# A change to a kernel

A Trainium2 kernel in raw Bass. Each change is traced through the code before it is run; then its result is given, and at the end why.

## The inputs

From the reference program:

~~~python
kernel_name = 'mk_perceiver_d1_seqx_r2_0fbcc1'
~~~

The reference program's inputs, by name, type and shape:

~~~text
x: float32 [1, 256, 512]
ctx_1024: float32 [1, 25088, 512]
L0_xattn_Wk: float32 [512, 512]
L0_xattn_Wv: float32 [512, 512]
L0_xattn_bv: float32 [512]
L0_xattn_Wq: float32 [512, 512]
L0_xattn_bq: float32 [512]
L0_xattn_Wo: float32 [512, 512]
L0_xattn_bo: float32 [512]
L0_attn_W1: float32 [512, 512]
L0_attn_W2: float32 [512, 512]
L0_attn_bias: float32 [512]
L0_attn_embeddings_table: float32 [21, 512]
L0_ffn_router_w: float32 [8, 512]
L0_ffn_expert_bias: float32 [8]
L0_ffn_w1: float32 [8, 1024, 512]
L0_ffn_w3: float32 [8, 1024, 512]
L0_ffn_w2: float32 [8, 512, 1024]
L0_ffn_sw1: float32 [2, 1024, 512]
L0_ffn_sw3: float32 [2, 1024, 512]
L0_ffn_sw2: float32 [2, 512, 1024]
~~~

## The kernel

This version passes the check below. Parts that the changes do not touch are left out, as marked.

~~~python
from contextlib import ExitStack
import math
import concourse.bass as bass
from concourse import mybir
P = 128
F32 = mybir.dt.float32
F16 = mybir.dt.float16
U32 = mybir.dt.uint32
ALU = mybir.AluOpType
ACT = mybir.ActivationFunctionType
AX = mybir.AxisListType
D = 512
DC = D // P
TOK = 256
TB = TOK // P
KEYS = 25088
KT = 7
GK = KT * P
NG = KEYS // GK
HALF = GK // 2
PAIRS = 4
TAPS = 21
NE = 8
NS = 2
NX = NS + NE
ND = NS + 3
NC = NX - ND
HID = 1024
HB = HID // P
HH = HID // 2
PIECE = 2048
PIECES = 3 * 4096 // PIECE
RAW = 3
SC = 1.0 / math.sqrt(D)
LN_P = 12 * math.log(2.0)
WSC = 64.0
EPS = 1e-5
def need(eng, sem, count):
    if not (isinstance(count, int) and count <= 0):
        eng.wait_ge(sem, count)
def perceiver_kernel(nc, x, ctx_nat, ctx_t, wmats, bq, bv, bo, bias, table, router, ebias, wexp, out):
    with ExitStack() as keep:
        def sb(name, shape, dt, stack=keep):
            return stack.enter_context(nc.sbuf_tensor(name, shape, dt))
        def sem(name):
            return keep.enter_context(nc.semaphore(name))
        ident = sb("ident", [P, P], F32)
        x_sb = sb("x_sb", [P, TB, D], F32)
        x1 = sb("x1", [P, TB, D], F32)
        acc = sb("acc", [P, TB, D], F32)
        bo_b = sb("bo_b", [P, D], F32)
        bias_b = sb("bias_b", [P, D], F32)
        ebias_b = sb("ebias_b", [P, NE], F32)
        bq_sb = sb("bq_sb", [P, DC], F32)
        bv_sb = sb("bv_sb", [P, DC], F32)
        table_sb = sb("table_sb", [P, DC, TAPS], F32)
        router_sb = sb("router_sb", [P, DC, NE], F32)
        stats = sb("stats", [P, TB, 6], F32)
        mv = sb("mv", [P, TB, 2], F32)
        var_e = sb("var_e", [P, TB], F32)
        std = sb("std", [P, TB], F32)
        rstd = sb("rstd", [P, TB], F32)
# ... lines 63 to 69 left out
        rden = sb("rden", [P, TB], F32)
# ... lines 71 to 94 left out
        wts = sb("wts", [P, 4, DC, D], F32, old)
# ... lines 96 to 100 left out
        xgh = sb("xgh", [P, DC, P], F16)
        xgl = sb("xgl", [P, DC, P], F16)
# ... lines 103 to 110 left out
        att = ExitStack()
# ... lines 112 to 119 left out
        pTl = sb("pTl", [P, KT, TOK], F16, att)
        qTh = sb("qTh", [P, DC, TOK], F16, att)
        qTl = sb("qTl", [P, DC, TOK], F16, att)
        att.close()
        wraw = sb("wraw", [P, RAW, PIECE], F32)
        wh = sb("wh", [P, 2, PIECES, PIECE], F16)
        wl = sb("wl", [P, 2, PIECES, PIECE], F16)
        t1 = sb("t1", [P, DC, TOK], F32)
        t2 = sb("t2", [P, DC, TOK], F32)
        xpad = sb("xpad", [P, DC, TAPS - 1 + TOK], F32)
        macc = sb("macc", [P, TB, D], F32)
        xTh = sb("xTh", [P, DC, TOK], F16)
        xTl = sb("xTl", [P, DC, TOK], F16)
        sil = sb("sil", [P, 2, TOK], F32)
        hf = sb("hf", [P, 2, TOK], F32)
        hh = sb("hh", [P, 4, TOK], F16)
        hl = sb("hl", [P, 4, TOK], F16)
        xn = prob[:, :, 0:D]
        xnT = rawN[:, 1, 0:2, :].rearrange("p a (b t) -> p (a b) t", t=TOK)
        qpT = rawN[:, 1, 2:4, :].rearrange("p a (b t) -> p (a b) t", t=TOK)
        ps = keep.enter_context(nc.psum_tensor("ps", [P, 8, 512], F32))
        psS = ps[:, 0:4, :]
        psT = ps[:, 4:6, :]
        psO = ps[:, 6:8, :]
        def cols(bank):
            return ps[:, bank:bank + 2, :].rearrange("p a (b t) -> p (a b) t", t=TOK)
        def w13(t, par, m):
# ... lines 147 to 149 left out
        s_x = sem("s_x")
        s_wqk = sem("s_wqk")
        s_small = sem("s_small")
# ... lines 153 to 156 left out
        s_ident = sem("s_ident")
        s_iota = sem("s_iota")
        s_init = sem("s_init")
        s_ln = sem("s_ln")
        s_std = sem("s_std")
        s_pe = sem("s_pe")
        s_ev = sem("s_ev")
        s_qh = sem("s_qh")
        s_ql = sem("s_ql")
        s_hiT = sem("s_hiT")
        s_loT = sem("s_loT")
# ... lines 168 to 178 left out
        s_PV = sem("s_PV")
        s_acc = sem("s_acc")
        s_den = sem("s_den")
        s_mid = sem("s_mid")
        s_zt = sem("s_zt")
        s_zero = sem("s_zero")
        s_gap = sem("s_gap")
# ... lines 186 to 196 left out
        s_xg = sem("s_xg")
        s_xgh = sem("s_xgh")
        s_xgl = sem("s_xgl")
# ... lines 200 to 211 left out
        s_wlo = sem("s_wlo")
# ... lines 213 to 221 left out
        PAIR_TILES = [(0, 2), (2, 4), (4, 6), (6, 7)]
# ... lines 223 to 225 left out
        def _(sp):
# ... lines 227 to 234 left out
            def load_t(g, slot):
                sp.dma_start(rawT[:, slot], ctx_t[g]).then_inc(s_rawT[slot], 16)
            def load_n(g, slot):
                sp.dma_start(rawN[:, slot], ctx_nat[g]).then_inc(s_rawN[slot], 16)
            def split_t(count):
                sp.wait_ge(s_hiT, 4 * count)
                sp.wait_ge(s_loT, 4 * count)
            def split_n(count):
                sp.wait_ge(s_hiN, 4 * count)
                sp.wait_ge(s_loN, 4 * count)
            load_t(0, 0)
            load_n(0, 0)
            load_t(1, 1)
            split_t(1)
            load_t(2, 0)
            sp.wait_ge(s_qh, 1)
            sp.wait_ge(s_ql, 1)
            load_n(1, 1)
            split_t(2)
            load_t(3, 1)
            split_n(1)
            load_n(2, 0)
            for m in range(2):
                sp.dma_start(wts[:, m], wmats[2 + m]).then_inc(s_wvo, 16)
            for m in range(2):
                sp.dma_start(wts[:, 2 + m], wmats[4 + m]).then_inc(s_w12, 16)
# ... lines 261 to 293 left out
        def _(pool):
            nc.gpsimd.memset(ident[:], 0.0).then_inc(s_ident, 1)
            pool.wait_ge(s_ident, 1)
            nc.gpsimd.affine_select(out=ident[:], in_=ident[:], compare_op=ALU.not_equal, fill=1.0, base=0,
                                    pattern=[[-1, P]], channel_multiplier=1).then_inc(s_ident, 1)
            nc.gpsimd.iota(iota8[:], pattern=[[1, NE]], base=0, channel_multiplier=0,
                           allow_small_or_imprecise_dtypes=True).then_inc(s_iota, 1)
            nc.gpsimd.memset(comb[:, :, 0:NS], 1.0 / (WSC * WSC)).then_inc(s_iota, 1)
            nc.gpsimd.iota(iota_s[:], pattern=[[1, P]], base=0, channel_multiplier=0,
                           allow_small_or_imprecise_dtypes=True).then_inc(s_iota, 1)
            nc.gpsimd.memset(ones16[:], 1.0).then_inc(s_iota, 1)
            pool.wait_ge(s_iota, 4)
            nc.gpsimd.affine_select(out=before16[:], in_=ones16[:], compare_op=ALU.is_gt, fill=0.0, base=0,
                                    pattern=[[1, P]], channel_multiplier=-1).then_inc(s_iota, 1)
            pool.wait_ge(s_ident, 2)
            nc.gpsimd.tensor_copy(ident16[:], ident[:]).then_inc(s_iota, 1)
        @block.scalar
        def _(act):
            def root(n):
                act.wait_ge(s_ln, 6 * n + 4)
                nc.scalar.activation(std[:], var_e[:], ACT.Sqrt).then_inc(s_std, 1)
            def hi_t(g, par, c):
                nc.scalar.activation(cTh[:, par, c], rawT[:, par, c], ACT.Copy).then_inc(s_hiT, 1)
            def hi_n(par, j):
                a, b = PAIR_TILES[j]
                nc.scalar.activation(cNh[:, par, a:b], rawN[:, par, a:b], ACT.Copy).then_inc(s_hiN, 1)
            def landed(sems, g, par):
                act.wait_ge(sems[par], (g - par) * 8 + 16)
            def softmax(n, par):
                act.wait_ge(s_ref, 2 * n + 2)
# ... lines 324 to 330 left out
            def prob_hi(g, j):
                a, b = PAIR_TILES[j]
                act.wait_ge(s_T, PAIRS * g + j + 1)
                nc.scalar.activation(pTh[:, a:b], psT[:, j % 2, 0:(b - a) * TOK].rearrange("p (a t) -> p a t", t=TOK),
                                     ACT.Copy).then_inc(s_pth, 1)
            root(0)
            landed(s_rawT, 0, 0)
            for c in range(DC):
                hi_t(0, 0, c)
            act.wait_ge(s_pe, 3)
            nc.scalar.activation(qTh[:], cols(4), ACT.Copy).then_inc(s_qh, 1)
            landed(s_rawN, 0, 0)
            for j in range(PAIRS):
                hi_n(0, j)
# ... lines 345 to 348 left out
            def step(g, par, more_t=True, more=True):
                need(act, s_PV, 2 * g)
                for j in (0, 1):
                    prob_hi(g, j)
                if more_t:
                    landed(s_rawT, g + 2, par)
                    act.wait_ge(s_S, 2 * g + 2)
                    for c in range(DC):
                        hi_t(g + 2, par, c)
                for j in (2, 3):
                    prob_hi(g, j)
                if more:
                    landed(s_rawN, g + 1, 1 - par)
                    for j in (0, 1):
                        hi_n(1 - par, j)
                    softmax(g + 1, 1 - par)
                    for j in (2, 3):
                        hi_n(1 - par, j)
# ... lines 367 to 372 left out
            step(NG - 1, 1, more_t=False, more=False)
            def split_hi(e, par, k):
                act.wait_ge(s_wraw[k % RAW], 32 * e + 16 * (k // RAW) + 16)
                nc.scalar.activation(wh[:, par, k], wraw[:, k % RAW], ACT.Copy, scale=WSC).then_inc(s_whi, 1)
            act.wait_ge(s_PV, 2 * NG)
            for k in range(4):
                split_hi(0, 0, k)
            act.wait_ge(s_pe, 5)
            for c in range(DC):
                nc.scalar.activation(t2[:, c], cols(2)[:, c], ACT.Identity, bias=bv_sb[:, c:c + 1]).then_inc(s_zt, 1)
            root(1)
            for k in range(4, PIECES):
                split_hi(0, 0, k)
            root(2)
            act.wait_ge(s_pe, 10)
            nc.scalar.activation(xTh[:], cols(0), ACT.Copy).then_inc(s_qh, 1)
            def silu(i, slot):
                act.wait_ge(s_H, i + 1)
                need(act, s_h, i - 1)
                nc.scalar.activation(sil[:, slot % 2], ps[:, slot, 0:TOK], ACT.Silu, scale=1.0 / WSC).then_inc(s_sil, 1)
            def hidden_hi(i, slot):
                act.wait_ge(s_h, i + 1)
                need(act, s_h2, i - 3)
                nc.scalar.activation(hh[:, slot], hf[:, slot % 2], ACT.Copy).then_inc(s_hh, 1)
            def expert(e, par):
                for b in range(HB):
                    i = HB * e + b
                    silu(i, b % 4)
                    if (e, b) == (0, 0):
                        act.wait_ge(s_gap, 1)
                        nc.scalar.activation(pr[:, :, 1:2], pr[:, :, 0:1], ACT.Exp).then_inc(s_gexp, 1)
                    if (e, b) == (0, 1):
                        nc.scalar.activation(xnh[:], acc[:], ACT.Copy).then_inc(s_xnh, 1)
                    if b >= 2:
                        if b == 2:
                            need(act, s_h2, HB * e)
                        split_hi(e + 1, 1 - par, b - 2)
                    hidden_hi(i, b % 4)
            for e in range(ND):
                expert(e, e % 2)
            def gathered_hi(r, bank):
                act.wait_ge(s_xg, r + 1)
                nc.scalar.activation(xgh[:], ps[:, bank, :].rearrange("p (c t) -> p c t", t=P), ACT.Copy)\
                    .then_inc(s_xgh, 1)
            def gathered(r):
                e, par = ND + r, (ND + r) % 2
                def half(h):
                    act.wait_ge(s_c1, 2 * r + h + 1)
                    need(act, s_cp, 2 * (r - 1) + h + 1)
                    nc.scalar.activation(csil[:, h], ps[:, 2 * h, :], ACT.Silu, scale=1.0 / WSC).then_inc(s_csil, 1)
                def hidden(h):
                    act.wait_ge(s_cT, 2 * r + h + 1)
                    nc.scalar.activation(chh[:, 4 * h:4 * h + 4], ps[:, 4 + h, :].rearrange("p (c t) -> p c t", t=P),
                                         ACT.Copy).then_inc(s_chh, 1)
                def split(k):
                    if r < NC - 1:
                        split_hi(e + 1, 1 - par, k)
                if r == 0:
                    act.wait_ge(s_h2, HB * ND)
                else:
                    act.wait_ge(s_cY, r)
                split(0)
                split(1)
                half(0)
                split(2)
                hidden(0)
                split(3)
                half(1)
                split(4)
                hidden(1)
                if r < NC - 1:
                    gathered_hi(r + 1, 4)
                split(5)
                act.wait_ge(s_cY, r + 1)
                nc.scalar.activation(yh[:], ps[:, 6, :], ACT.Copy, scale=1.0 / WSC).then_inc(s_yh, 1)
            gathered_hi(0, 6)
            for r in range(NC):
                gathered(r)
        @block.vector
        def _(dve):
            V = nc.vector
            def norm(n, src, dst):
                for b in range(TB):
                    V.bn_stats(stats[:, b], src[:, b]).then_inc(s_ln, 1)
                dve.wait_ge(s_ln, 6 * n + 2)
                for b in range(TB):
                    last = V.bn_aggr(mv[:, b], stats[:, b])
                last.then_inc(s_ln, 1)
                dve.wait_ge(s_ln, 6 * n + 3)
                V.tensor_scalar(var_e[:], mv[:, :, 1], EPS, None, ALU.add).then_inc(s_ln, 1)
                dve.wait_ge(s_std, n + 1)
                V.reciprocal(rstd[:], std[:]).then_inc(s_ln, 1)
                dve.wait_ge(s_ln, 6 * n + 5)
                for b in range(TB):
                    last = V.tensor_scalar(dst[:, b], src[:, b], mv[:, b, 0:1], rstd[:, b:b + 1],
                                           ALU.subtract, ALU.mult)
                last.then_inc(s_ln, 1)
            def lo_t(g, par, c):
                dve.wait_ge(s_hiT, 4 * g + c + 1)
                V.tensor_tensor(cTl[:, par, c], rawT[:, par, c], cTh[:, par, c], ALU.subtract).then_inc(s_loT, 1)
            def lo_n(g, par, j):
                a, b = PAIR_TILES[j]
                dve.wait_ge(s_hiN, 4 * g + j + 1)
                V.tensor_tensor(cNl[:, par, a:b], rawN[:, par, a:b], cNh[:, par, a:b], ALU.subtract).then_inc(s_loN, 1)
            def reference_max(n, par):
                for b in range(TB):
# ... lines 479 to 490 left out
            def accumulate(g, par):
# ... lines 492 to 497 left out
                for b in range(TB):
                    dve.wait_ge(s_PV, 2 * g + b + 1)
                    V.scalar_tensor_tensor(acc[:, b], acc[:, b], alpha[:, par, b:b + 1], psO[:, b],
                                           ALU.mult, ALU.add).then_inc(s_acc, 1)
            V.memset(mx[:], -1e30).then_inc(s_init, 1)
            V.memset(den[:], 0.0).then_inc(s_init, 1)
            V.memset(acc[:], 0.0).then_inc(s_init, 1)
            dve.wait_ge(s_x, 16)
            norm(0, x_sb, xn)
            dve.wait_ge(s_pe, 1)
            V.tensor_copy(xnT, cols(4)).then_inc(s_ev, 1)
            dve.wait_ge(s_pe, 2)
            dve.wait_ge(s_small, 16 * 7)
            for c in range(DC):
                last = V.tensor_scalar(qpT[:, c], cols(6)[:, c], bq_sb[:, c:c + 1], None, ALU.add)
            last.then_inc(s_ev, 1)
            for c in range(DC):
                lo_t(0, 0, c)
            for b in range(TB):
                last = V.tensor_tensor(x1[:, b], x_sb[:, b], bo_b[:], ALU.add)
            last.then_inc(s_init, 1)
            dve.wait_ge(s_qh, 1)
            V.tensor_tensor(qTl[:], cols(4), qTh[:], ALU.subtract).then_inc(s_ql, 1)
            for j in range(PAIRS):
                lo_n(0, 0, j)
            dve.wait_ge(s_init, 3)
            reference_max(0, 0)
            for c in range(DC):
                lo_t(1, 1, c)
            def step(g, par, more_t=True, more=True):
                for j in (0, 1):
                    prob_lo(g, j)
                if more_t:
                    for c in (0, 1, 2):
                        lo_t(g + 2, par, c)
                for j in (2, 3):
                    prob_lo(g, j)
                if more_t:
                    lo_t(g + 2, par, 3)
                if more:
                    reference_max(g + 1, 1 - par)
                    for j in range(PAIRS):
                        lo_n(g + 1, 1 - par, j)
                accumulate(g, par)
# ... lines 542 to 547 left out
            step(NG - 1, 1, more_t=False, more=False)
            def split_lo(e, par, k):
                dve.wait_ge(s_whi, PIECES * e + k + 1)
                V.scalar_tensor_tensor(wl[:, par, k], wraw[:, k % RAW], WSC, wh[:, par, k],
                                       ALU.mult, ALU.subtract).then_inc(s_wlo, 1)
            steps = [0]
            def done(ins):
                steps[0] += 1
                ins.then_inc(s_mid, 1)
                dve.wait_ge(s_mid, steps[0])
            dve.wait_ge(s_den, 2 * NG)
            done(V.reciprocal(rden[:], den[:]))
            dve.wait_ge(s_acc, 2 * NG)
            for b in range(TB):
                last = V.tensor_scalar(acc[:, b], acc[:, b], rden[:, b:b + 1], None, ALU.mult)
            last.then_inc(s_ev, 1)
            done(V.memset(xpad[:, :, 0:TAPS - 1], 0.0))
            dve.wait_ge(s_pe, 4)
            V.tensor_copy(t1[:], cols(0)).then_inc(s_ev, 1)
            for k in range(4):
                split_lo(0, 0, k)
            dve.wait_ge(s_pe, 6)
            done(V.tensor_tensor(x1[:], x1[:], ps[:, 4:6, :], ALU.add))
            norm(1, x1, acc)
            dve.wait_ge(s_pe, 7)
            V.tensor_copy(xpad[:, :, TAPS - 1:], cols(0)).then_inc(s_ev, 1)
            dve.wait_ge(s_ev, 5)
            for j in range(1, TAPS):
                for c in range(DC):
                    src = xpad[:, c, TAPS - 1 - j:TAPS - 1 - j + TOK]
                    tap = table_sb[:, c, j:j + 1]
                    if j == 1:
                        last = V.tensor_scalar(t1[:, c], src, tap, None, ALU.mult)
                    else:
                        dve.wait_ge(s_zero, DC * (j - 2) + c + 1)
                        last = V.scalar_tensor_tensor(t1[:, c], src, tap, t1[:, c], ALU.mult, ALU.add)
                    last.then_inc(s_zero, 1)
            for b in range(TB):
                last = V.tensor_tensor(x1[:, b], x1[:, b], bias_b[:], ALU.add)
            done(last)
            for k in range(4, PIECES):
                split_lo(0, 0, k)
            dve.wait_ge(s_pe, 9)
            done(V.tensor_tensor(macc[:], x1[:], ps[:, 2:4, :], ALU.add))
            norm(2, macc, acc)
            dve.wait_ge(s_qh, 2)
            V.tensor_tensor(xTl[:], cols(0), xTh[:], ALU.subtract).then_inc(s_ql, 1)
            V.tensor_copy(t2[:], cols(0)).then_inc(s_ev, 1)
            def route_top():
                dve.wait_ge(s_pe, 11)
                for b in range(TB):
                    last = V.tensor_tensor(logits[:, b], ps[:, 6, NE * b:NE * b + NE], ebias_b[:], ALU.add)
                done(last)
# ... lines 601 to 651 left out
            def route_places_t():
                dve.wait_ge(s_placeT, 1)
                V.tensor_copy(placeT[:, 0:4], ps[:, 6, :].bitcast(F16).rearrange("p (r t) -> p r t", t=TOK))\
                    .then_inc(s_placed, 1)
                V.tensor_copy(placeT[:, 4], ps[:, 7, 0:TOK // 2].bitcast(F16)).then_inc(s_placed, 1)
            def rows_lo():
                dve.wait_ge(s_xnh, 1)
                V.tensor_tensor(xnl[:], acc[:], xnh[:], ALU.subtract).then_inc(s_xnl, 1)
            routing = {(0, 0): route_top, (0, 1): route_weights, (0, 2): rows_lo, (0, 5): route_order,
                       (0, 6): route_mine, (1, 4): route_places, (2, 4): route_places_t}
            def product(i, slot):
                dve.wait_ge(s_sil, i + 1)
# ... lines 664 to 683 left out
            def expert(e, par):
                for b in range(HB):
                    i = HB * e + b
                    if e > 0 and b == 2:
                        combine(e - 1)
                    product(i, b % 4)
                    if (e, b) in routing:
                        routing[e, b]()
                    if b >= 2:
                        split_lo(e + 1, 1 - par, b - 2)
                    hidden_lo(i, b % 4)
            for e in range(ND):
                expert(e, e % 2)
            def gathered_lo(r, bank):
                dve.wait_ge(s_xg, r + 1)
                V.tensor_copy(xgl[:], ps[:, bank, :].rearrange("p (c t) -> p c t", t=P)).then_inc(s_xgl, 1)
            def gathered(r):
                e, par = ND + r, (ND + r) % 2
                def half(h):
                    dve.wait_ge(s_csil, 2 * r + h + 1)
                    need(dve, s_cT, 2 * (r - 1) + h + 1)
                    V.tensor_tensor(ch[:, h], csil[:, h], ps[:, 2 * h + 1, :], ALU.mult).then_inc(s_cp, 1)
                def hidden(h):
                    dve.wait_ge(s_chh, 2 * r + h + 1)
                    V.tensor_tensor(chl[:, 4 * h:4 * h + 4], ps[:, 4 + h, :].rearrange("p (c t) -> p c t", t=P),
                                    chh[:, 4 * h:4 * h + 4], ALU.subtract).then_inc(s_chl, 1)
                def split(k):
                    if r < NC - 1:
                        split_lo(e + 1, 1 - par, k)
                if r == 0:
                    combine(ND - 1)
                split(0)
                split(1)
                half(0)
                if r > 0:
                    combine(e - 1)
                split(2)
                hidden(0)
                split(3)
                half(1)
                split(4)
                hidden(1)
                if r < NC - 1:
                    gathered_lo(r + 1, 7)
                split(5)
                dve.wait_ge(s_yh, r + 1)
                V.scalar_tensor_tensor(yl[:], ps[:, 6, :], 1.0 / WSC, yh[:], ALU.mult, ALU.subtract).then_inc(s_yl, 1)
            gathered_lo(0, 7)
            for r in range(NC):
                gathered(r)
            combine(NX - 1)
        @block.tensor
        def _(pe):
            mm = nc.tensor.matmul
            def transpose_rows(bank, src):
                for c in range(DC):
                    for b in range(TB):
                        last = nc.tensor.transpose(cols(bank)[:, c, b * P:(b + 1) * P], src[:, b, c * P:(c + 1) * P],
                                                   ident[:])
                last.then_inc(s_pe, 1)
            def project_t(bank, w, src):
                for o in range(DC):
                    for c in range(DC):
                        last = mm(cols(bank)[:, o], wts[:, w, c, o * P:(o + 1) * P], src[:, c],
                                  start=(c == 0), stop=(c == DC - 1))
                last.then_inc(s_pe, 1)
            def project(bank, w, src, first=True, final=True):
                for b in range(TB):
                    for c in range(DC):
                        last = mm(ps[:, bank + b, :], src(c, b), wts[:, w, c, :],
                                  start=(first and c == 0), stop=(final and c == DC - 1))
                last.then_inc(s_pe, 1)
            def scores(n, par, b):
                for c in range(DC):
                    for q, k in ((qTh, cTh), (qTh, cTl), (qTl, cTh)):
# ... lines 759 to 768 left out
                                                   prob[:, q, t * P:(t + 1) * P], ident[:])
                last.then_inc(s_T, 1)
            pe.wait_ge(s_ident, 2)
            pe.wait_ge(s_ln, 6)
            transpose_rows(4, xn)
            pe.wait_ge(s_ev, 1)
            pe.wait_ge(s_wqk, 32)
            project_t(6, 0, xnT)
            pe.wait_ge(s_ev, 2)
            project_t(4, 1, qpT)
            pe.wait_ge(s_qh, 1)
            pe.wait_ge(s_ql, 1)
            pe.wait_ge(s_hiT, 4)
            pe.wait_ge(s_loT, 4)
            for b in range(TB):
                scores(0, 0, b)
            def step(g, par, more=True):
                pe.wait_ge(s_exp, 2 * g + 2)
                need(pe, s_ptl, PAIRS * g)
# ... lines 788 to 814 left out
            step(NG - 3, 1)
            step(NG - 2, 0)
            step(NG - 1, 1, more=False)
            pe.wait_ge(s_ev, 3)
            transpose_rows(0, acc)
            pe.wait_ge(s_ev, 4)
            pe.wait_ge(s_wvo, 32)
            project_t(2, 0, t1)
            pe.wait_ge(s_zt, DC)
            project(4, 1, lambda c, b: t2[:, c, b * P:(b + 1) * P])
            pe.wait_ge(s_ln, 12)
            transpose_rows(0, acc)
            pe.wait_ge(s_ev, 5)
            pe.wait_ge(s_w12, 32)
            for b in range(TB):
                for c in range(DC):
                    last = mm(ps[:, 2 + b, :], xpad[:, c, TAPS - 1 + b * P:TAPS - 1 + (b + 1) * P], wts[:, 2, c, :],
                              start=(c == 0), stop=False)
            last.then_inc(s_pe, 1)
            for c in range(DC):
                pe.wait_ge(s_zero, DC * (TAPS - 2) + c + 1)
                for b in range(TB):
                    last = mm(ps[:, 2 + b, :], t1[:, c, b * P:(b + 1) * P], wts[:, 3, c, :],
                              start=False, stop=(c == DC - 1))
            last.then_inc(s_pe, 1)
            pe.wait_ge(s_ln, 18)
            transpose_rows(0, acc)
            pe.wait_ge(s_ev, 6)
            for b in range(TB):
                for c in range(DC):
                    last = mm(ps[:, 6, NE * b:NE * b + NE], t2[:, c, b * P:(b + 1) * P], router_sb[:, c],
                              start=(c == 0), stop=(c == DC - 1))
            last.then_inc(s_pe, 1)
            pe.wait_ge(s_qh, 2)
            pe.wait_ge(s_ql, 2)
            def first(e, par, b):
                i = HB * e + b
                if b == 0:
                    pe.wait_ge(s_whi, PIECES * e + 4)
                    pe.wait_ge(s_wlo, PIECES * e + 4)
                need(pe, s_h, i - 3)
                for m in range(2):
                    for c in range(DC):
                        for w, xt in ((wh, xTh), (wh, xTl), (wl, xTh)):
                            last = mm(ps[:, b % 4, m * TOK:(m + 1) * TOK], w13(w, par, m)[:, c, b * P:(b + 1) * P],
                                      xt[:, c], start=(c == 0 and w is wh and xt is xTh),
                                      stop=(c == DC - 1 and w is wl))
                last.then_inc(s_H, 1)
# ... lines 863 to 908 left out
            def expert(e, par):
                for b in range(2, HB + 2):
                    if b < HB:
                        first(e, par, b)
                    elif e < ND - 1:
                        first(e + 1, 1 - par, b - HB)
                    if (e, b) in routing:
                        routing[e, b]()
                    second(e, par, b - 2)
# ... lines 918 to 969 left out
                    gather(r + 1, 4, 7)
                output(1).then_inc(s_cY, 1)
            first(0, 0, 0)
            first(0, 0, 1)
            for e in range(ND):
                expert(e, e % 2)
            for r in range(NC):
                gathered(r)
            scatter(NC - 1)
def kernel(**inputs):
# ... lines 980 to 1007 left out
    args, ins = [], {}
    for name, v in arrays.items():
        ins[f"{name}_dram"] = np.ascontiguousarray(v)
        args.append(nc.dram_tensor(f"{name}_dram", v.shape, mybir.dt.from_np(v.dtype), kind="ExternalInput").ap())
    args.append(nc.dram_tensor("out_dram", a["x"].shape, F32, kind="ExternalOutput").ap())
# ... lines 1013 to 1016 left out
~~~

## The check

Each version is built for the chip and then run in the instruction-level simulator with its race detector on. The run must end, and the outputs must be finite and agree with the reference within bounds. A version can fail by a data race, a semaphore race, a deadlock, NaN or inf, wrong values, a read of memory that it has not written, or a refusal by the build. The simulator fills memory that was never written with NaN and refuses most reads of bytes that still belong to an earlier tile. The race detector takes semaphore waits and drains, with what follows from them, as order. Queue order serves between TensorE's matmuls and transposes, except in the row-tile case below; on another engine it does not order a compute instruction's write after an earlier compute instruction's read, whatever the distance. It also counts as data races, when nothing orders them, two engines on one PSUM bank and 32-partition quadrant, reads included; two matmuls from different row tiles of one tiling mode into one bank and quadrant; and two Pool instructions in which different Q7 cores both read or both write the same 16 partitions, the cores being counted from each operand's start partition. A wait on an engine's compute instruction covers its earlier compute instructions. Most reads of SBUF or PSUM bytes last written under another tensor's name are refused, padding included.

## Change 1, to the kernel above

~~~diff
--- before.py
+++ after.py
@@ -20,6 +20,7 @@
 HALF = GK // 2
 PAIRS = 4
 TAPS = 21
+PE_TAPS = [(3, j) for j in range(1, TAPS)] + [(2, j) for j in range(TAPS - 5, TAPS)]
 NE = 8
 NS = 2
 NX = NS + NE
@@ -120,10 +121,10 @@
         pTl = sb("pTl", [P, KT, TOK], F16, att)
         qTh = sb("qTh", [P, DC, TOK], F16, att)
         qTl = sb("qTl", [P, DC, TOK], F16, att)
+        diag = sb("diag", [P, len(PE_TAPS), P], F32, att)
         att.close()
         wraw = sb("wraw", [P, RAW, PIECE], F32)
         wh = sb("wh", [P, 2, PIECES, PIECE], F16)
-        wl = sb("wl", [P, 2, PIECES, PIECE], F16)
         t1 = sb("t1", [P, DC, TOK], F32)
         t2 = sb("t2", [P, DC, TOK], F32)
         xpad = sb("xpad", [P, DC, TAPS - 1 + TOK], F32)
@@ -134,6 +135,7 @@
         hf = sb("hf", [P, 2, TOK], F32)
         hh = sb("hh", [P, 4, TOK], F16)
         hl = sb("hl", [P, 4, TOK], F16)
+        wl = sb("wl", [P, 2, PIECES, PIECE], F16)
         xn = prob[:, :, 0:D]
         xnT = rawN[:, 1, 0:2, :].rearrange("p a (b t) -> p (a b) t", t=TOK)
         qpT = rawN[:, 1, 2:4, :].rearrange("p a (b t) -> p (a b) t", t=TOK)
@@ -157,10 +159,17 @@
         s_ident = sem("s_ident")
         s_iota = sem("s_iota")
         s_init = sem("s_init")
-        s_ln = sem("s_ln")
+        s_dve = sem("s_dve")
+        s_var = sem("s_var")
         s_std = sem("s_std")
+        s_norm = sem("s_norm")
         s_pe = sem("s_pe")
         s_ev = sem("s_ev")
+        s_eva = sem("s_eva")
+        s_res = sem("s_res")
+        s_diag = sem("s_diag")
+        s_xh = sem("s_xh")
+        s_xl = sem("s_xl")
         s_qh = sem("s_qh")
         s_ql = sem("s_ql")
         s_hiT = sem("s_hiT")
@@ -179,7 +188,6 @@
         s_PV = sem("s_PV")
         s_acc = sem("s_acc")
         s_den = sem("s_den")
-        s_mid = sem("s_mid")
         s_zt = sem("s_zt")
         s_zero = sem("s_zero")
         s_gap = sem("s_gap")
@@ -247,8 +255,8 @@
             load_t(1, 1)
             split_t(1)
             load_t(2, 0)
-            sp.wait_ge(s_qh, 1)
-            sp.wait_ge(s_ql, 1)
+            sp.wait_ge(s_qh, 2)
+            sp.wait_ge(s_ql, 2)
             load_n(1, 1)
             split_t(2)
             load_t(3, 1)
@@ -307,11 +315,22 @@
                                     pattern=[[1, P]], channel_multiplier=-1).then_inc(s_iota, 1)
             pool.wait_ge(s_ident, 2)
             nc.gpsimd.tensor_copy(ident16[:], ident[:]).then_inc(s_iota, 1)
+            pool.wait_ge(s_x, 16)
+            pool.wait_ge(s_small, 16 * 7)
+            for b in range(TB):
+                nc.gpsimd.tensor_tensor(x1[:, b], x_sb[:, b], bo_b[:], ALU.add).then_inc(s_res, 1)
+            for n, (c, j) in enumerate(PE_TAPS):
+                nc.gpsimd.tensor_scalar(diag[:, n], ident[:], table_sb[:, c, j:j + 1], None, ALU.mult)\
+                    .then_inc(s_diag, 1)
+            for b in range(TB):
+                pool.wait_ge(s_norm, 2 * TB)
+                nc.gpsimd.tensor_tensor(x1[:, b], x1[:, b], bias_b[:], ALU.add).then_inc(s_res, 1)
         @block.scalar
         def _(act):
-            def root(n):
-                act.wait_ge(s_ln, 6 * n + 4)
-                nc.scalar.activation(std[:], var_e[:], ACT.Sqrt).then_inc(s_std, 1)
+            def root(m):
+                act.wait_ge(s_var, m + 1)
+                nc.scalar.activation(std[:, m % TB:m % TB + 1], var_e[:, m % TB:m % TB + 1], ACT.Sqrt)\
+                    .then_inc(s_std, 1)
             def hi_t(g, par, c):
                 nc.scalar.activation(cTh[:, par, c], rawT[:, par, c], ACT.Copy).then_inc(s_hiT, 1)
             def hi_n(par, j):
@@ -334,11 +353,20 @@
                 nc.scalar.activation(pTh[:, a:b], psT[:, j % 2, 0:(b - a) * TOK].rearrange("p (a t) -> p a t", t=TOK),
                                      ACT.Copy).then_inc(s_pth, 1)
             root(0)
+            root(1)
+            act.wait_ge(s_pe, 2)
+            nc.scalar.activation(xnT[:, 2:4], cols(4)[:, 2:4], ACT.Copy).then_inc(s_eva, 1)
             landed(s_rawT, 0, 0)
             for c in range(DC):
                 hi_t(0, 0, c)
-            act.wait_ge(s_pe, 3)
-            nc.scalar.activation(qTh[:], cols(4), ACT.Copy).then_inc(s_qh, 1)
+            act.wait_ge(s_small, 16 * 7)
+            act.wait_ge(s_pe, 4)
+            for c in (2, 3):
+                last = nc.scalar.activation(qpT[:, c], cols(6)[:, c], ACT.Identity, bias=bq_sb[:, c:c + 1])
+            last.then_inc(s_eva, 1)
+            for h in range(2):
+                act.wait_ge(s_pe, 5 + h)
+                nc.scalar.activation(qTh[:, 2 * h:2 * h + 2], cols(4)[:, 2 * h:2 * h + 2], ACT.Copy).then_inc(s_qh, 1)
             landed(s_rawN, 0, 0)
             for j in range(PAIRS):
                 hi_n(0, j)
@@ -375,17 +403,28 @@
                 act.wait_ge(s_wraw[k % RAW], 32 * e + 16 * (k // RAW) + 16)
                 nc.scalar.activation(wh[:, par, k], wraw[:, k % RAW], ACT.Copy, scale=WSC).then_inc(s_whi, 1)
             act.wait_ge(s_PV, 2 * NG)
-            for k in range(4):
-                split_hi(0, 0, k)
-            act.wait_ge(s_pe, 5)
+            split_hi(0, 0, 0)
+            act.wait_ge(s_pe, 8)
+            nc.scalar.activation(t1[:, 2:4], cols(0)[:, 2:4], ACT.Copy).then_inc(s_eva, 1)
+            split_hi(0, 0, 1)
+            split_hi(0, 0, 2)
             for c in range(DC):
+                act.wait_ge(s_pe, 9 + c // 2)
                 nc.scalar.activation(t2[:, c], cols(2)[:, c], ACT.Identity, bias=bv_sb[:, c:c + 1]).then_inc(s_zt, 1)
-            root(1)
-            for k in range(4, PIECES):
-                split_hi(0, 0, k)
+            split_hi(0, 0, 3)
             root(2)
-            act.wait_ge(s_pe, 10)
-            nc.scalar.activation(xTh[:], cols(0), ACT.Copy).then_inc(s_qh, 1)
+            split_hi(0, 0, 4)
+            root(3)
+            act.wait_ge(s_pe, 14)
+            nc.scalar.activation(xpad[:, 2:4, TAPS - 1:], cols(0)[:, 2:4], ACT.Copy).then_inc(s_eva, 1)
+            split_hi(0, 0, 5)
+            act.wait_ge(s_pe, 15)
+            nc.scalar.activation(t1[:, 3], ps[:, 6, 0:TOK], ACT.Copy).then_inc(s_eva, 1)
+            root(4)
+            root(5)
+            for h in range(2):
+                act.wait_ge(s_pe, 19 + h)
+                nc.scalar.activation(xTh[:, 2 * h:2 * h + 2], cols(6)[:, 2 * h:2 * h + 2], ACT.Copy).then_inc(s_xh, 1)
             def silu(i, slot):
                 act.wait_ge(s_H, i + 1)
                 need(act, s_h, i - 1)
@@ -398,10 +437,10 @@
                 for b in range(HB):
                     i = HB * e + b
                     silu(i, b % 4)
-                    if (e, b) == (0, 0):
+                    if (e, b) == (0, 1):
                         act.wait_ge(s_gap, 1)
                         nc.scalar.activation(pr[:, :, 1:2], pr[:, :, 0:1], ACT.Exp).then_inc(s_gexp, 1)
-                    if (e, b) == (0, 1):
+                    if (e, b) == (0, 2):
                         nc.scalar.activation(xnh[:], acc[:], ACT.Copy).then_inc(s_xnh, 1)
                     if b >= 2:
                         if b == 2:
@@ -410,10 +449,12 @@
                     hidden_hi(i, b % 4)
             for e in range(ND):
                 expert(e, e % 2)
-            def gathered_hi(r, bank):
+            def gathered_rows(r, bank_h, bank_l):
                 act.wait_ge(s_xg, r + 1)
-                nc.scalar.activation(xgh[:], ps[:, bank, :].rearrange("p (c t) -> p c t", t=P), ACT.Copy)\
+                nc.scalar.activation(xgh[:], ps[:, bank_h, :].rearrange("p (c t) -> p c t", t=P), ACT.Copy)\
                     .then_inc(s_xgh, 1)
+                nc.scalar.activation(xgl[:], ps[:, bank_l, :].rearrange("p (c t) -> p c t", t=P), ACT.Copy)\
+                    .then_inc(s_xgl, 1)
             def gathered(r):
                 e, par = ND + r, (ND + r) % 2
                 def half(h):
@@ -441,32 +482,37 @@
                 split(4)
                 hidden(1)
                 if r < NC - 1:
-                    gathered_hi(r + 1, 4)
+                    gathered_rows(r + 1, 4, 7)
                 split(5)
                 act.wait_ge(s_cY, r + 1)
                 nc.scalar.activation(yh[:], ps[:, 6, :], ACT.Copy, scale=1.0 / WSC).then_inc(s_yh, 1)
-            gathered_hi(0, 6)
+            gathered_rows(0, 6, 7)
             for r in range(NC):
                 gathered(r)
         @block.vector
         def _(dve):
             V = nc.vector
-            def norm(n, src, dst):
-                for b in range(TB):
-                    V.bn_stats(stats[:, b], src[:, b]).then_inc(s_ln, 1)
-                dve.wait_ge(s_ln, 6 * n + 2)
-                for b in range(TB):
+            steps = [0]
+            def done(ins):
+                steps[0] += 1
+                ins.then_inc(s_dve, 1)
+                dve.wait_ge(s_dve, steps[0])
+            def norm(m, blocks, src, dst):
+                for b in blocks:
+                    last = V.bn_stats(stats[:, b], src[:, b])
+                done(last)
+                for b in blocks:
                     last = V.bn_aggr(mv[:, b], stats[:, b])
-                last.then_inc(s_ln, 1)
-                dve.wait_ge(s_ln, 6 * n + 3)
-                V.tensor_scalar(var_e[:], mv[:, :, 1], EPS, None, ALU.add).then_inc(s_ln, 1)
-                dve.wait_ge(s_std, n + 1)
-                V.reciprocal(rstd[:], std[:]).then_inc(s_ln, 1)
-                dve.wait_ge(s_ln, 6 * n + 5)
-                for b in range(TB):
-                    last = V.tensor_scalar(dst[:, b], src[:, b], mv[:, b, 0:1], rstd[:, b:b + 1],
-                                           ALU.subtract, ALU.mult)
-                last.then_inc(s_ln, 1)
+                done(last)
+                for b in blocks:
+                    V.tensor_scalar(var_e[:, b:b + 1], mv[:, b, 1:2], EPS, None, ALU.add).then_inc(s_var, 1)
+                dve.wait_ge(s_std, m + len(blocks))
+                for b in blocks:
+                    last = V.reciprocal(rstd[:, b:b + 1], std[:, b:b + 1])
+                done(last)
+                for b in blocks:
+                    V.tensor_scalar(dst[:, b], src[:, b], mv[:, b, 0:1], rstd[:, b:b + 1],
+                                    ALU.subtract, ALU.mult).then_inc(s_norm, 1)
             def lo_t(g, par, c):
                 dve.wait_ge(s_hiT, 4 * g + c + 1)
                 V.tensor_tensor(cTl[:, par, c], rawT[:, par, c], cTh[:, par, c], ALU.subtract).then_inc(s_loT, 1)
@@ -503,21 +549,20 @@
             V.memset(den[:], 0.0).then_inc(s_init, 1)
             V.memset(acc[:], 0.0).then_inc(s_init, 1)
             dve.wait_ge(s_x, 16)
-            norm(0, x_sb, xn)
+            norm(0, (0, 1), x_sb, xn)
             dve.wait_ge(s_pe, 1)
-            V.tensor_copy(xnT, cols(4)).then_inc(s_ev, 1)
-            dve.wait_ge(s_pe, 2)
+            V.tensor_copy(xnT[:, 0:2], cols(4)[:, 0:2]).then_inc(s_ev, 1)
             dve.wait_ge(s_small, 16 * 7)
-            for c in range(DC):
+            dve.wait_ge(s_pe, 3)
+            for c in (0, 1):
                 last = V.tensor_scalar(qpT[:, c], cols(6)[:, c], bq_sb[:, c:c + 1], None, ALU.add)
             last.then_inc(s_ev, 1)
             for c in range(DC):
                 lo_t(0, 0, c)
-            for b in range(TB):
-                last = V.tensor_tensor(x1[:, b], x_sb[:, b], bo_b[:], ALU.add)
-            last.then_inc(s_init, 1)
-            dve.wait_ge(s_qh, 1)
-            V.tensor_tensor(qTl[:], cols(4), qTh[:], ALU.subtract).then_inc(s_ql, 1)
+            for h in range(2):
+                dve.wait_ge(s_qh, h + 1)
+                V.tensor_tensor(qTl[:, 2 * h:2 * h + 2], cols(4)[:, 2 * h:2 * h + 2], qTh[:, 2 * h:2 * h + 2],
+                                ALU.subtract).then_inc(s_ql, 1)
             for j in range(PAIRS):
                 lo_n(0, 0, j)
             dve.wait_ge(s_init, 3)
@@ -550,51 +595,57 @@
                 dve.wait_ge(s_whi, PIECES * e + k + 1)
                 V.scalar_tensor_tensor(wl[:, par, k], wraw[:, k % RAW], WSC, wh[:, par, k],
                                        ALU.mult, ALU.subtract).then_inc(s_wlo, 1)
-            steps = [0]
-            def done(ins):
-                steps[0] += 1
-                ins.then_inc(s_mid, 1)
-                dve.wait_ge(s_mid, steps[0])
             dve.wait_ge(s_den, 2 * NG)
             done(V.reciprocal(rden[:], den[:]))
             dve.wait_ge(s_acc, 2 * NG)
             for b in range(TB):
-                last = V.tensor_scalar(acc[:, b], acc[:, b], rden[:, b:b + 1], None, ALU.mult)
-            last.then_inc(s_ev, 1)
-            done(V.memset(xpad[:, :, 0:TAPS - 1], 0.0))
-            dve.wait_ge(s_pe, 4)
-            V.tensor_copy(t1[:], cols(0)).then_inc(s_ev, 1)
+                V.tensor_scalar(acc[:, b], acc[:, b], rden[:, b:b + 1], None, ALU.mult).then_inc(s_ev, 1)
+            V.memset(xpad[:, :, 0:TAPS - 1], 0.0).then_inc(s_zero, 1)
+            dve.wait_ge(s_pe, 7)
+            V.tensor_copy(t1[:, 0:2], cols(0)[:, 0:2]).then_inc(s_ev, 1)
             for k in range(4):
                 split_lo(0, 0, k)
-            dve.wait_ge(s_pe, 6)
-            done(V.tensor_tensor(x1[:], x1[:], ps[:, 4:6, :], ALU.add))
-            norm(1, x1, acc)
-            dve.wait_ge(s_pe, 7)
-            V.tensor_copy(xpad[:, :, TAPS - 1:], cols(0)).then_inc(s_ev, 1)
-            dve.wait_ge(s_ev, 5)
-            for j in range(1, TAPS):
-                for c in range(DC):
-                    src = xpad[:, c, TAPS - 1 - j:TAPS - 1 - j + TOK]
-                    tap = table_sb[:, c, j:j + 1]
-                    if j == 1:
-                        last = V.tensor_scalar(t1[:, c], src, tap, None, ALU.mult)
-                    else:
-                        dve.wait_ge(s_zero, DC * (j - 2) + c + 1)
-                        last = V.scalar_tensor_tensor(t1[:, c], src, tap, t1[:, c], ALU.mult, ALU.add)
-                    last.then_inc(s_zero, 1)
+            dve.wait_ge(s_res, TB)
             for b in range(TB):
-                last = V.tensor_tensor(x1[:, b], x1[:, b], bias_b[:], ALU.add)
-            done(last)
-            for k in range(4, PIECES):
-                split_lo(0, 0, k)
-            dve.wait_ge(s_pe, 9)
-            done(V.tensor_tensor(macc[:], x1[:], ps[:, 2:4, :], ALU.add))
-            norm(2, macc, acc)
-            dve.wait_ge(s_qh, 2)
-            V.tensor_tensor(xTl[:], cols(0), xTh[:], ALU.subtract).then_inc(s_ql, 1)
-            V.tensor_copy(t2[:], cols(0)).then_inc(s_ev, 1)
+                dve.wait_ge(s_pe, 11 + b)
+                done(V.tensor_tensor(x1[:, b], x1[:, b], ps[:, 4 + b, :], ALU.add))
+                norm(TB + b, (b,), x1, acc)
+                if b == 0:
+                    split_lo(0, 0, 4)
+            dve.wait_ge(s_pe, 13)
+            V.tensor_copy(xpad[:, 0:2, TAPS - 1:], cols(0)[:, 0:2]).then_inc(s_ev, 1)
+            dve.wait_ge(s_ev, 6)
+            dve.wait_ge(s_eva, 4)
+            dve.wait_ge(s_zero, 1)
+            order_dve = [(c, j) for j in range(1, TAPS) for c in (0, 1)]
+            order_dve += [(2, j) for j in range(1, TAPS) if (2, j) not in PE_TAPS]
+            step_of = {}
+            for n, (c, j) in enumerate(order_dve):
+                src = xpad[:, c, TAPS - 1 - j:TAPS - 1 - j + TOK]
+                tap = table_sb[:, c, j:j + 1]
+                if j == 1:
+                    last = V.tensor_scalar(t1[:, c], src, tap, None, ALU.mult)
+                else:
+                    dve.wait_ge(s_zero, step_of[c])
+                    last = V.scalar_tensor_tensor(t1[:, c], src, tap, t1[:, c], ALU.mult, ALU.add)
+                last.then_inc(s_zero, 1)
+                step_of[c] = n + 2
+            dve.wait_ge(s_pe, 16)
+            dve.wait_ge(s_zero, step_of[2])
+            V.tensor_tensor(t1[:, 2], t1[:, 2], ps[:, 7, 0:TOK], ALU.add).then_inc(s_zero, 1)
+            dve.wait_ge(s_res, 2 * TB)
+            for b in range(TB):
+                dve.wait_ge(s_pe, 17 + b)
+                done(V.tensor_tensor(macc[:, b], x1[:, b], ps[:, 2 + b, :], ALU.add))
+                norm(2 * TB + b, (b,), macc, acc)
+            for h in range(2):
+                dve.wait_ge(s_xh, h + 1)
+                V.tensor_tensor(xTl[:, 2 * h:2 * h + 2], cols(6)[:, 2 * h:2 * h + 2], xTh[:, 2 * h:2 * h + 2],
+                                ALU.subtract).then_inc(s_xl, 1)
+            V.tensor_copy(t2[:], cols(6)).then_inc(s_ev, 1)
+            split_lo(0, 0, 5)
             def route_top():
-                dve.wait_ge(s_pe, 11)
+                dve.wait_ge(s_pe, 21)
                 for b in range(TB):
                     last = V.tensor_tensor(logits[:, b], ps[:, 6, NE * b:NE * b + NE], ebias_b[:], ALU.add)
                 done(last)
@@ -657,7 +708,7 @@
             def rows_lo():
                 dve.wait_ge(s_xnh, 1)
                 V.tensor_tensor(xnl[:], acc[:], xnh[:], ALU.subtract).then_inc(s_xnl, 1)
-            routing = {(0, 0): route_top, (0, 1): route_weights, (0, 2): rows_lo, (0, 5): route_order,
+            routing = {(0, 1): route_top, (0, 2): route_weights, (0, 3): rows_lo, (0, 5): route_order,
                        (0, 6): route_mine, (1, 4): route_places, (2, 4): route_places_t}
             def product(i, slot):
                 dve.wait_ge(s_sil, i + 1)
@@ -694,9 +745,6 @@
                     hidden_lo(i, b % 4)
             for e in range(ND):
                 expert(e, e % 2)
-            def gathered_lo(r, bank):
-                dve.wait_ge(s_xg, r + 1)
-                V.tensor_copy(xgl[:], ps[:, bank, :].rearrange("p (c t) -> p c t", t=P)).then_inc(s_xgl, 1)
             def gathered(r):
                 e, par = ND + r, (ND + r) % 2
                 def half(h):
@@ -723,36 +771,30 @@
                 half(1)
                 split(4)
                 hidden(1)
-                if r < NC - 1:
-                    gathered_lo(r + 1, 7)
                 split(5)
                 dve.wait_ge(s_yh, r + 1)
                 V.scalar_tensor_tensor(yl[:], ps[:, 6, :], 1.0 / WSC, yh[:], ALU.mult, ALU.subtract).then_inc(s_yl, 1)
-            gathered_lo(0, 7)
             for r in range(NC):
                 gathered(r)
             combine(NX - 1)
         @block.tensor
         def _(pe):
             mm = nc.tensor.matmul
-            def transpose_rows(bank, src):
-                for c in range(DC):
-                    for b in range(TB):
+            def transpose_rows(bank, src, sem, count):
+                for b in range(TB):
+                    pe.wait_ge(sem, count + b + 1)
+                    for c in range(DC):
                         last = nc.tensor.transpose(cols(bank)[:, c, b * P:(b + 1) * P], src[:, b, c * P:(c + 1) * P],
                                                    ident[:])
-                last.then_inc(s_pe, 1)
+                        if b == TB - 1 and c % 2 == 1:
+                            last.then_inc(s_pe, 1)
             def project_t(bank, w, src):
                 for o in range(DC):
                     for c in range(DC):
                         last = mm(cols(bank)[:, o], wts[:, w, c, o * P:(o + 1) * P], src[:, c],
                                   start=(c == 0), stop=(c == DC - 1))
-                last.then_inc(s_pe, 1)
-            def project(bank, w, src, first=True, final=True):
-                for b in range(TB):
-                    for c in range(DC):
-                        last = mm(ps[:, bank + b, :], src(c, b), wts[:, w, c, :],
-                                  start=(first and c == 0), stop=(final and c == DC - 1))
-                last.then_inc(s_pe, 1)
+                    if o % 2 == 1:
+                        last.then_inc(s_pe, 1)
             def scores(n, par, b):
                 for c in range(DC):
                     for q, k in ((qTh, cTh), (qTh, cTl), (qTl, cTh)):
@@ -769,15 +811,16 @@
                                                    prob[:, q, t * P:(t + 1) * P], ident[:])
                 last.then_inc(s_T, 1)
             pe.wait_ge(s_ident, 2)
-            pe.wait_ge(s_ln, 6)
-            transpose_rows(4, xn)
+            transpose_rows(4, xn, s_norm, 0)
             pe.wait_ge(s_ev, 1)
+            pe.wait_ge(s_eva, 1)
             pe.wait_ge(s_wqk, 32)
             project_t(6, 0, xnT)
             pe.wait_ge(s_ev, 2)
+            pe.wait_ge(s_eva, 2)
             project_t(4, 1, qpT)
-            pe.wait_ge(s_qh, 1)
-            pe.wait_ge(s_ql, 1)
+            pe.wait_ge(s_qh, 2)
+            pe.wait_ge(s_ql, 2)
             pe.wait_ge(s_hiT, 4)
             pe.wait_ge(s_loT, 4)
             for b in range(TB):
@@ -815,38 +858,56 @@
             step(NG - 3, 1)
             step(NG - 2, 0)
             step(NG - 1, 1, more=False)
-            pe.wait_ge(s_ev, 3)
-            transpose_rows(0, acc)
-            pe.wait_ge(s_ev, 4)
+            transpose_rows(0, acc, s_ev, 2)
+            pe.wait_ge(s_ev, 5)
+            pe.wait_ge(s_eva, 3)
             pe.wait_ge(s_wvo, 32)
             project_t(2, 0, t1)
             pe.wait_ge(s_zt, DC)
-            project(4, 1, lambda c, b: t2[:, c, b * P:(b + 1) * P])
-            pe.wait_ge(s_ln, 12)
-            transpose_rows(0, acc)
-            pe.wait_ge(s_ev, 5)
+            for b in range(TB):
+                for c in range(DC):
+                    last = mm(ps[:, 4 + b, :], t2[:, c, b * P:(b + 1) * P], wts[:, 1, c, :],
+                              start=(c == 0), stop=(c == DC - 1))
+                last.then_inc(s_pe, 1)
+            transpose_rows(0, acc, s_norm, TB)
+            pe.wait_ge(s_ev, 6)
+            pe.wait_ge(s_eva, 4)
             pe.wait_ge(s_w12, 32)
             for b in range(TB):
                 for c in range(DC):
-                    last = mm(ps[:, 2 + b, :], xpad[:, c, TAPS - 1 + b * P:TAPS - 1 + (b + 1) * P], wts[:, 2, c, :],
-                              start=(c == 0), stop=False)
-            last.then_inc(s_pe, 1)
-            for c in range(DC):
-                pe.wait_ge(s_zero, DC * (TAPS - 2) + c + 1)
-                for b in range(TB):
-                    last = mm(ps[:, 2 + b, :], t1[:, c, b * P:(b + 1) * P], wts[:, 3, c, :],
-                              start=False, stop=(c == DC - 1))
-            last.then_inc(s_pe, 1)
-            pe.wait_ge(s_ln, 18)
-            transpose_rows(0, acc)
-            pe.wait_ge(s_ev, 6)
+                    mm(ps[:, 2 + b, :], xpad[:, c, TAPS - 1 + b * P:TAPS - 1 + (b + 1) * P], wts[:, 2, c, :],
+                       start=(c == 0), stop=False)
+            pe.wait_ge(s_diag, len(PE_TAPS))
+            pe.wait_ge(s_zero, 1)
+            for n, (c, j) in enumerate(PE_TAPS):
+                bank = 6 if c == 3 else 7
+                final = n + 1 == len(PE_TAPS) or PE_TAPS[n + 1][0] != c
+                last = mm(ps[:, bank, 0:TOK], diag[:, n], xpad[:, c, TAPS - 1 - j:TAPS - 1 - j + TOK],
+                          start=(n == 0 or PE_TAPS[n - 1][0] != c), stop=final)
+                if final:
+                    last.then_inc(s_pe, 1)
+            def memory(b, c, stop=False):
+                return mm(ps[:, 2 + b, :], t1[:, c, b * P:(b + 1) * P], wts[:, 3, c, :], start=False, stop=stop)
+            pe.wait_ge(s_zero, 1 + 2 * (TAPS - 1))
             for b in range(TB):
-                for c in range(DC):
-                    last = mm(ps[:, 6, NE * b:NE * b + NE], t2[:, c, b * P:(b + 1) * P], router_sb[:, c],
-                              start=(c == 0), stop=(c == DC - 1))
-            last.then_inc(s_pe, 1)
-            pe.wait_ge(s_qh, 2)
-            pe.wait_ge(s_ql, 2)
+                memory(b, 0)
+                memory(b, 1)
+            pe.wait_ge(s_eva, 5)
+            memory(0, 3)
+            memory(1, 3)
+            pe.wait_ge(s_zero, 1 + 2 * (TAPS - 1) + TAPS - 1 - 5 + 1)
+            for b in range(TB):
+                memory(b, 2, True).then_inc(s_pe, 1)
+            transpose_rows(6, acc, s_norm, 2 * TB)
+            pe.wait_ge(s_xh, 2)
+            pe.wait_ge(s_xl, 2)
+            def router_logits():
+                pe.wait_ge(s_ev, 7)
+                for b in range(TB):
+                    for c in range(DC):
+                        last = mm(ps[:, 6, NE * b:NE * b + NE], t2[:, c, b * P:(b + 1) * P], router_sb[:, c],
+                                  start=(c == 0), stop=(c == DC - 1))
+                last.then_inc(s_pe, 1)
             def first(e, par, b):
                 i = HB * e + b
                 if b == 0:
@@ -970,6 +1031,7 @@
                     gather(r + 1, 4, 7)
                 output(1).then_inc(s_cY, 1)
             first(0, 0, 0)
+            router_logits()
             first(0, 0, 1)
             for e in range(ND):
                 expert(e, e % 2)
~~~

### Trace

1. Hunks in order.
- `PE_TAPS`: 20 taps of chunk 3, then (2,16)..(2,20), 25 in all.
- `diag` added last in `att`; `wl` moved behind `hl`.
- Semaphores: `s_ln` and `s_mid` removed; `s_dve`, `s_var`, `s_norm`, `s_eva`, `s_res`, `s_diag`, `s_xh`, `s_xl` added.
- SP: `load_n(1, 1)` waits for `s_qh`/`s_ql` at 2.
- Pool: `x1` sums, `diag`, bias add.
- ACT: `root` per block, half evacuations, reordered `split_hi`, the exp and `xnh` one block later, `gathered_rows`.
- DVE: `norm` over blocks, half evacuations, 55 tap steps, routing one block later, `gathered_lo` removed.
- PE: half signals in `transpose_rows` and `project_t`, tap matmuls, `memory`, transposes into banks 6/7, `router_logits` between two `first` calls.

2. Space. `diag` takes 25*128*4 = 12800 bytes per partition. The new tensors total wraw 24576 + wh 49152 + t1 4096 + t2 4096 + xpad 4416 + macc 4096 + xTh/xTl 4096 + sil/hf 4096 + hh/hl 4096 = 102720, then wl 49152, ending at 151872 above the att base. Most `att` declarations are left out. Their uses suggest rawT/rawN 57344, four f16 splits 57344, prob 7168, pTh/pTl 7168, qTh/qTl 4096 = 133120, so `diag` would be 133120..145920. The peak stays at 151872.

3. Is `diag` overwritten before PE reads it? wl parity 0 would cover 102720..127296 and parity 1 127296..151872. `split_lo(0, 0, k)` runs before the tap matmuls but touches parity 0 only. Parity 1 is first written in expert 0, b = 2, after DVE has waited for `s_pe` 16 and beyond. On those sizes `diag` survives; the bases are not printed. The small tensors now lie lower, over other att buffers. Their first writes follow `s_PV` at 2*NG on ACT, and the DVE accumulate waits on `s_PV`, so PE's reads and the writes feeding them are done.

4. First norm. DVE increments `s_var` to 1, 2; roots 0 and 1 raise `s_std` to 2; DVE waits `0 + 2`. `s_norm` reaches 2. PE waits 1 and 2 in `transpose_rows(4, xn, s_norm, 0)`. Its incs fall at b = 1, c = 1 (bank 4 complete, `s_pe` 1) and c = 3 (bank 5, `s_pe` 2). DVE reads bank 4 while PE writes bank 5; ACT reads bank 5 at 2. No shared bank.

5. Projections. `project_t(6, ...)` gives 3 (bank 6, DVE) and 4 (bank 7, ACT); `s_ev` 2 and `s_eva` 2 gate the next. `project_t(4, ...)` gives 5, 6. ACT takes bank 4 then 5, and DVE follows by `s_qh` 1, 2. The `s_qh`, `s_ql` waits at 2 protect xnT/qpT in rawN slot 1 before `load_n(1, 1)`. The ACT bias read is behind `s_small` 112.

6. Pool. `x1` is written behind `s_x` and `s_small`. `ident` is behind `s_ident` 2. All operands are SBUF starting at partition 0, so each core stays in its own partitions; the Trainium skill's GPSIMD page gives each core its own 16. No PSUM operand appears. DVE waits `s_res` 2 before adding into x1. Pool's bias add waits `s_norm` 4, reached after both second norms have read x1; DVE waits `s_res` 4 before macc. Both directions are ordered.

7. After attention. acc blocks raise `s_ev` to 3 and 4; PE waits 3, 4. Transposes give 7, 8. DVE's t1[:, 0:2] gives `s_ev` 5, ACT's other half `s_eva` 3. `project_t(2, ...)` gives 9, 10, and ACT reads with `9 + c // 2`, right for banks 2 and 3. The output projection gives 11, 12; DVE reads bank 4 + b at 11 + b. Transposes give 13, 14.

8. Does the ACT/DVE interleaving deadlock? DVE blocks at `split_lo` 3 until ACT has passed t2, needing `s_pe` 10; PE needs `s_ev` 5 and `s_eva` 3, both already issued before the block. DVE then waits `s_std` 3, and ACT has split 3 followed by root(2). DVE's piece 4 matches ACT's piece 4, then root(3). ACT's wait for 14 needs `s_norm` 4, which follows root(3). The order advances.

9. Reuse of stats, mv, rstd by the same block: the Trainium skill's vector page says same-engine order alone does not make dependent data safe. Each producer has `done`, or the var/std round trip. An old rstd read is covered by a later `done` wait before the next reciprocal. acc rewriting in norms 2/3 follows `s_pe` 11, past transposes 7/8; norms 4/5 follow 17, past 13/14.

10. Taps. xpad padding is `s_zero` 1; n = 0 yields 2, n = 39 yields 41, and n = 54 yields 56. `step_of[c] = n + 2` agrees at n = 0, 20 and 54. DVE covers (0,j), (1,j), then (2,1)..(2,15). PE starts bank 6 at n = 0, finishes at n = 19 (`s_pe` 15), starts bank 7 at n = 20, finishes at n = 24 (16). ACT copies bank 6 into t1[:, 3]. DVE adds bank 7 after waiting 16 and 56, raising `s_zero` to 57. PE waits 41, `s_eva` 5, then 1+40+20-5+1 = 57. All 80 taps are counted once. A diagonal transposes to itself, so the product scales each partition correctly.

11. Accumulation flags. Banks 2 and 3 start once each at c = 0; `memory` uses start=False. Intervening starts are in banks 6 and 7, so by the PSUM page's zero region rule they clear nothing in 2 or 3. Final increments 17 and 18 release banks 2 and 3 separately.

12. Last transposes. Bank 6's ACT reader is closed by `s_eva` 5, bank 7's DVE reader by 57. Halves 19, 20 feed xTh; DVE follows through `s_xh`. The t2 copy comes after both, giving `s_ev` 7. Router logits wait 7 before overwriting bank 6, and give `s_pe` 21, which `route_top` awaits. `first(0, 0, 0)` writes bank 0, whose reader is closed by `s_ev` 6.

13. Delayed routing. PE issues the logits before `first(0, 0, 1)`, so DVE's product 1 and then route_top can proceed. ACT waits `s_gap` after silu 1, and DVE needs only `s_sil` 2 before it. xnh precedes rows_lo at b = 3. The full PE routing and route bodies are left out.

14. xgl moves to ACT behind the same `s_xg`, with the same inc count. PE issues gather(r + 1) after earlier xgl readers, and completion covers them. ACT reads banks 4 and 7 sequentially. The bodies of gather and first_gather are not printed, but their counts need no change.

15. The riskiest new access is PE's read of `diag` beside relocated wl; it is closed by `pe.wait_ge(s_diag, len(PE_TAPS))` and by parity 1 waiting until expert 0. The printed counts and bank handovers agree, so a pass is forecast, with residual risk in hidden users of renamed counts and the layout.

Verdict before the run: it passes the check (chance of passing: 83 in 100).

### Result

The version passed the check.

## Why change 1 passed

A near version failed with a data race:

~~~text
PsumBankConflict: PSUM bank conflict (core 0): PE WRITE(ps) and the earlier DVE READ(ps) both use PSUM bank 0, partitions 0-31, and nothing orders them: the earlier instruction is DVE instruction #700 and engine PE is only synchronized with DVE instructions through #699.
Prior Instruction I-1517 : DVE TensorCopy out=[dt.float32@t2_set:[[1024, 128], [1, 1024]]] in=[dt.float32@ps_set:[[4096, 128], [1, 1024]]]  update:S[s_ev]++1
[cut]
~~~

From that version to this one:

~~~diff
--- before.py
+++ after.py
@@ -425,5 +425,5 @@
             for h in range(2):
                 act.wait_ge(s_pe, 19 + h)
-                nc.scalar.activation(xTh[:, 2 * h:2 * h + 2], cols(0)[:, 2 * h:2 * h + 2], ACT.Copy).then_inc(s_xh, 1)
+                nc.scalar.activation(xTh[:, 2 * h:2 * h + 2], cols(6)[:, 2 * h:2 * h + 2], ACT.Copy).then_inc(s_xh, 1)
             def silu(i, slot):
                 act.wait_ge(s_H, i + 1)
@@ -641,7 +641,7 @@
             for h in range(2):
                 dve.wait_ge(s_xh, h + 1)
-                V.tensor_tensor(xTl[:, 2 * h:2 * h + 2], cols(0)[:, 2 * h:2 * h + 2], xTh[:, 2 * h:2 * h + 2],
+                V.tensor_tensor(xTl[:, 2 * h:2 * h + 2], cols(6)[:, 2 * h:2 * h + 2], xTh[:, 2 * h:2 * h + 2],
                                 ALU.subtract).then_inc(s_xl, 1)
-            V.tensor_copy(t2[:], cols(0)).then_inc(s_ev, 1)
+            V.tensor_copy(t2[:], cols(6)).then_inc(s_ev, 1)
             split_lo(0, 0, 5)
             def route_top():
@@ -899,5 +899,5 @@
             for b in range(TB):
                 memory(b, 2, True).then_inc(s_pe, 1)
-            transpose_rows(0, acc, s_norm, 2 * TB)
+            transpose_rows(6, acc, s_norm, 2 * TB)
             pe.wait_ge(s_xh, 2)
             pe.wait_ge(s_xl, 2)
~~~

The easiest place to break is the handover after the last norm. PE issues `first(0, 0, 0)`, which writes bank 0, before `router_logits()`, which holds the only `pe.wait_ge(s_ev, 7)`. Ahead of `first`, PE has waited for `s_xh` 2 and `s_xl` 2, so DVE is covered through the second `xTl` subtraction but not through the later `t2` copy.

`transpose_rows(6, acc, s_norm, 2 * TB)` keeps this right: `V.tensor_copy(t2[:], cols(6))` reads banks 6 and 7. Bank 0's last reader, the DVE copy into `xpad`, is covered by `pe.wait_ge(s_ev, 6)`. Bank 6 is rewritten by the logits only after `s_ev` 7. The transposes may enter banks 6 and 7 because PE has waited for `s_eva` 5 and `s_zero` 57.

The near version used `cols(0)`. The message names that copy, I-1517 (`t2_set`, `s_ev`), as DVE #700, with PE synchronized only through #699, in count the last `xTl` subtraction. The PE write is not named; it is likely the first matmul of `first(0, 0, 0)`.

The deciding rule, in the message, the check and the PSUM page, is that two engines need an order per bank and 32-partition quadrant, reads included. The page makes an overlap a hardware error on trn2; no chip run is shown.

The trace in hindsight. The forecast was right. Step 12 decided it: bank 0's reader is closed by `s_ev` 6, bank 6's by `s_eva` 5, bank 7's by 57, and the logits wait for `s_ev` 7. It did not remark that `first(0, 0, 0)` runs before that last wait, and step 15 ranked `diag` as the riskiest access instead.

Recounted: 40 + 15 + 25 = 80 taps, final `s_zero` 57, peak 151872 on the assumed sizes.

Steps 2 and 3 rested on inferred att sizes; steps 13 and 14 on left-out route and gather bodies. The pass settles for the checker the doubts over layout and hidden users of renamed counts.

To carry over. When a matmul is moved ahead of a wait, or a late PSUM copy is added, list the last reader of each bank the matmul writes and check that PE's waits before it reach that very instruction, not the one before it on the same engine.
